# A change to a kernel

A Trainium2 kernel in raw Bass. Each change is traced through the code before it is run; then its result is given, and at the end why.

## The inputs

From the reference program:

~~~python
kernel_name = 'mk_vit_tower_d1_tok_img768_r4_e8acd8'
~~~

The reference program's inputs, by name, type and shape:

~~~text
x: float32 [64, 3, 224, 224]
L0_tok_freq_weight_h: float32 [16]
L0_tok_freq_weight_w: float32 [9]
L0_tok_proj_w: float32 [192, 432]
L0_tok_proj_b: float32 [192]
L0_tok_cls_token: float32 [1, 1, 192]
L0_tok_position_embeddings: float32 [1, 197, 192]
L0_attn_A_re: float32 [192, 64]
L0_attn_A_im: float32 [192, 64]
L0_attn_B_mat: float32 [192, 64]
L0_attn_C_mat: float32 [192, 64]
L0_attn_delta: float32 [192]
L0_ffn_router_w: float32 [192, 8]
L0_ffn_w_gate: float32 [8, 192, 192]
L0_ffn_w_up: float32 [8, 192, 192]
L0_ffn_w_down: float32 [8, 192, 192]
L0_ffn_ws_gate: float32 [192, 768]
L0_ffn_ws_up: float32 [192, 768]
L0_ffn_ws_down: float32 [768, 192]
L0_ffn_sg_w: float32 [192, 1]
L0_ffn_sg_b: float32 [1]
~~~

## The kernel

This version passes the check below. Parts that the changes do not touch are left out, as marked.

~~~python
from contextlib import ExitStack
import numpy as np
import concourse.bass as bass
from concourse import mybir
F32 = mybir.dt.float32
F16 = mybir.dt.float16
U32 = mybir.dt.uint32
ALU = mybir.AluOpType
ACT = mybir.ActivationFunctionType
B, C, IMG, P = 64, 3, 224, 16
SIDE = IMG // P
NPATCH = SIDE * SIDE
HALF = NPATCH // 2
SEQ = NPATCH + 1
D = 192
# ... lines 16 to 19 left out
NST = 64
E, HE, HS = 8, 192, 768
# ... lines 22 to 39 left out
RW = SKIP + 1 + HALF + TC
# ... lines 41 to 43 left out
BT, NT = 512, 4
LAST_NT = 3
NBLK = NTOK // BT + 1
CLASS_TILE = LAST_NT - 1
NSH = HS // 128
# ... lines 49 to 51 left out
W_EXPERT = 4 * HE + 2 * D
W_COLS = W_SHARED + E * W_EXPERT
UNIT = BT
# ... lines 55 to 62 left out
NU = 60
NLATE = 5
NOW = NBLK - NLATE
PACE = [5, 5, 4] * ((NBLK - 1) // 3) + [8]
XR = 8
# ... lines 68 to 74 stand in the diff
        for s in range(P):
            q = ((-r) % P, (-s) % P)
            if q == (r, s):
                selfs.append((r, s))
            elif (r, s) < q:
                pairs.append(((r, s), q))
    first = [p for p, _ in pairs] + selfs[:2]
    second = [q for _, q in pairs] + selfs[:2]
# ... lines 83 to 137 left out
def clear_corners(nc, tile, done):
    for first, last, width in ((32, 64, TC - 32), (64, HALF, TC - 64)):
        nc.vector.memset(tile[first:last, :, :, width:TC], 0.0).then_inc(done, 1)
def load_toeplitz(queue, pairs, tile, n, landed):
    at, step = n * CG * RW, (2 * RW, CG // 2)
    for first, last, width in BANDS:
        queue.dma_start(tile[first:last, :, :, 0:width].rearrange("p q c t w -> p (q c) (t w)"),
                        bass.AP(pairs.tensor, at + 2 * (SKIP + 1 + first),
                                [(2, last - first), step, (1, 2 * width)])).then_inc(landed, 16)
    queue.dma_start(tile[HALF:HALF + 1].rearrange("p q c t w -> p (q c) (t w)"),
                    bass.AP(pairs.tensor, at + 2 * SKIP, [(RW * D, 1), step, (1, 2 * TC)])).then_inc(landed, 16)
def embed(nc, io, outer, u, area, taps, pairs, resid, cls, consts, early_in, corners, row_out, yc, uc, k0, spare, weights):
    with ExitStack() as ctx:
        def sb(name, shape, dt=F32):
            return ctx.enter_context(nc.sbuf_tensor(name, shape, dt))
        def sem(name):
            return outer.enter_context(nc.semaphore(name))
# ... lines 155 to 207 left out
        s = {name: sem(name) for name in names}
        x_in = [sem(f"x_in{i}") for i in range(NSLOT)]
        e_in = [sem(f"e_in{i}") for i in range(2)]
# ... lines 211 to 384 left out
        def tensor(pe):
# ... lines 386 to 395 left out
            def tap_products(g, m):
                half, n = divmod((g - KG) * GI + m, NCG // 2)
                part = slice(half * NST, (half + 1) * NST)
# ... lines 399 to 441 left out
            def step(ins):
                n[0] += 1
                ins.then_inc(s["vector_done"], 1)
                dve.wait_ge(s["vector_done"], n[0])
# ... lines 446 to 627 left out
        return {"sync": sync, "tensor": tensor, "scalar": scalar, "gpsimd": gpsimd, "vector": vector, "sems": s,
                "class_rows": class_rows, "class_products": class_products, "rows_stored": rows_stored}
def mix(nc, outer, embedded, u, area, pairs, early_in, corners, row_out, spare, io, weights):
    with ExitStack() as ctx:
        def sb(name, shape, dt=F32):
            return ctx.enter_context(nc.sbuf_tensor(name, shape, dt))
        def sem(name):
            return outer.enter_context(nc.semaphore(name))
# ... lines 636 to 642 left out
        t_in = [sem(f"t_in{i}") for i in range(NTAP)]
        conv0, conv1, y0, y1 = (sem(n) for n in ("conv0", "conv1", "y0", "y1"))
        u_ready, out_done = embedded["sems"]["u_ready"], embedded["sems"]["out_done"]
        def channel(n, q, c):
            return n // HG * DH + q * DQ + n % HG * CQ + c
        def sync(sp):
            def load(n):
                if n < HG:
                    load_toeplitz(sp, pairs, early[n % NEARLY], n, early_in[n % NEARLY])
                else:
                    load_toeplitz(sp, pairs, t[n % NTAP], n, t_in[n % NTAP])
# ... lines 654 to 666 left out
        def tensor(pe):
            pe.wait_ge(u_ready, NG + 1)
            pe.wait_ge(out_done, 16 * 2)
            for n in range(NCG):
# ... lines 671 to 683 left out
                for bank, done in enumerate((conv0, conv1)):
# ... lines 685 to 695 left out
                    last.then_inc(done, 1)
# ... lines 697 to 727 left out
        def done(queue):
# ... lines 729 to 740 left out
def load_weights(queue, io, weights, n):
    at, width = weight_pieces()[n]
    queue.dma_start(weights["stage"][n % 2][:, 0:width], io["w_all"][:, at:at + width]).then_inc(weights["in"][n % 2], 16)
def load_constants(nc, io, ctx):
    def sb(name, shape, dt=F32):
        return ctx.enter_context(nc.sbuf_tensor(name, shape, dt))
    k = {"w_r": sb("wrf", [128, 2, E + 1]),
# ... lines 748 to 753 left out
         "in": ctx.enter_context(nc.semaphore("const_in"))}
    return k
def feed_forward(nc, io, embedded, mixing, sums, row_out, weights, resid, cls, routed, parts, out, consts):
    with ExitStack() as ctx:
        t = {"w": [ctx.enter_context(nc.sbuf_tensor(f"ffn_w_{n}", [128, W_COLS], F16)) for n in ("hi", "lo")],
             "ident": consts["ident"],
             "units": ctx.enter_context(nc.sbuf_tensor("units", [128, 2, NU], U32)),
             "expert": ctx.enter_context(nc.sbuf_tensor("expert", [128, NU], F32)),
             "pairs": ctx.enter_context(nc.sbuf_tensor("pairs", [128, 1], U32)),
             "xt": [ctx.enter_context(nc.sbuf_tensor(f"xt{i}", [128, 3, BT], F16)) for i in range(XR)],
# ... lines 764 to 770 stand in the diff
        block = ctx.enter_context(nc.Block())
# ... lines 772 to 832 left out
def shared_expert(nc, io, outer, sems, t, mixing, row_out, weights, resid, cls, routed, out, consts):
    with ExitStack() as ctx:
        def sb(name, shape, dt=F32):
            return ctx.enter_context(nc.sbuf_tensor(name, shape, dt))
        def sem(name):
            return outer.enter_context(nc.semaphore(name))
# ... lines 839 to 843 left out
        ones = sb("ones", [128, 128], F16)
# ... lines 845 to 853 left out
        stage = weights["stage"]
# ... lines 855 to 890 left out
        over = stage[0][:, table_at:table_at + E * NBLK].rearrange("p (e b) -> p e b", e=E)
        units = sb("units_of", [128, E])
        table_at += E * NBLK
        starts = stage[0][:, table_at:table_at + (E + 1) * E].rearrange("p (a e) -> p a e", e=E)
        start = sb("start", [128, E + 1])
        jump = sb("jump", [128, E + 1])
        ge, gj = (stage[1][:, i * NU * (E + 1):(i + 1) * NU * (E + 1)].rearrange("p (u e) -> p u e", u=NU)
# ... lines 898 to 904 stand in the diff
        hf = [sb(f"hf{i}", [128, BT]) for i in range(2)]
# ... lines 906 to 911 left out
        px16 = [psx[:, i].bitcast(F16) for i in range(2)]
# ... lines 913 to 923 stand in the diff
        def schedule(body):
            at = 0
            for p, n in enumerate(PACE):
                body(p, at, n)
                at += n
            assert at == NSH * NOW
        def turn(p):
            return 2 if p and PACE[p - 1] == 4 else 1
        def sync(sp):
            def load(b, q):
                n = patch_tiles(b)
                for half in range(2):
                    at = 1 + half * HALF + b * NT
                    sp.dma_start(hin[q][half * B:(half + 1) * B, 0:n],
                                 resid.rearrange("(b l) d -> b l d", l=SEQ)[:, at:at + n]).then_inc(s[f"rows_in{q}"], 16)
# ... lines 939 to 947 left out
            sp.dma_start(t["class"][:], cls[0:1].to_broadcast([128, D])).then_inc(s["class_in"], 16)
            stage_in(2)
            stage_in(3)
            for b in range(NBLK - 2):
                sp.wait_ge(s["h2_ready"], b + 1)
                load(b + 2, b % 2)
                if b + 2 == NBLK - 1:
                    sp.dma_start(hin[b % 2][:, CLASS_TILE], cls[1:2].to_broadcast([128, D])).then_inc(s["class_in"], 16)
# ... lines 956 to 961 left out
            sp.wait_ge(s["units_ready"], 1)
# ... lines 963 to 972 left out
            for q in range(NR):
                sp.wait_ge(s[f"sent{q}"], 32 * sum(tiles(b) for b in range(q, NBLK, NR)))
        def tensor(pe):
            def transposes(b, nt):
                pe.wait_ge(s["xlo_ready"], b + 1)
                for c in range(3):
                    if c == 2 and b:
                        pe.wait_ge(s["ranks_read"], b)
# ... lines 981 to 983 left out
                    if c:
                        last.then_inc(s["xt_ps"], 1)
            def router(b, nt):
                pe.wait_ge(s["xt_0"], b + 1)
                pe.wait_ge(s["xt_a"], b + 1)
# ... lines 989 to 994 left out
                last.then_inc(s["lg_ps"], 1)
# ... lines 996 to 1004 left out
            def up(c):
                b, m = divmod(c, NSH)
                if c >= 2:
                    pe.wait_ge(s["hf_ready"], c - 1)
                for k, (ps, done) in enumerate(((psg, "g_ps"), (psu, "u_ps"))):
# ... lines 1010 to 1014 left out
                    last.then_inc(s[done], 1)
            def down(c):
                b, m = divmod(c, NSH)
                pe.wait_ge(s["hl_ready"], c + 1)
                for t in range(NT):
                    if m == 0 and t % 2 == 0 and b:
                        pe.wait_ge(s["out_ready"], 2 * (b - 1) + t // 2 + 1)
# ... lines 1022 to 1028 left out
                last.then_inc(s["down"], 1)
# ... lines 1030 to 1035 left out
            def body(p, at, n):
                for i in range(n):
                    c = at + i
                    up(c)
                    if i == turn(p):
                        ranks(p)
                    if c == 2:
                        pe.wait_ge(s["stage_lo"], 4)
                    if c >= 2:
                        down(c - 2)
                    if i == 2 and p + 1 < NBLK:
                        transposes(p + 1, tiles(p + 1))
                    if i == 3 and p + 1 < NBLK:
                        router(p + 1, tiles(p + 1))
# ... lines 1050 to 1052 left out
        def scalar(act):
# ... lines 1054 to 1104 left out
            def body(p, at, n):
                r = p + 1
                for i in range(n):
                    c = at + i
                    silu(c)
                    if c:
                        high(c - 1)
                    if i == 0 and r < NBLK:
                        normal(r, tiles(r))
                        x_high(r, tiles(r))
                    if i == 1:
                        tanh(p, tiles(p))
                    if i == 2 and r < NBLK:
                        x_out(r, tiles(r))
                    if i == 3 and staged_at(p):
                        stage_high(staged_at(p))
            schedule(body)
            high(NSH * NOW - 1)
        def gpsimd(pool):
# ... lines 1124 to 1144 left out
            def send(b, t):
                q = b % NR
                if t == 0:
                    pool.wait_ge(s["slots_ready"], b + 1)
                    if b == NBLK - 1:
                        pool.wait_ge(s["near"], 16 * E)
                    if b:
                        pool.wait_ge(s["carried"], b)
                    nc.gpsimd.tensor_tensor(carry[:], eps[:, 0], eps[:, 0], ALU.add).then_inc(s["carried"], 1)
                for k in range(2):
                    nc.gpsimd.indirect_dma_start(
                        out=routed[:, :], out_offset=bass.IndirectOffsetOnAxis(ap=slot[q][:, k, t:t + 1], axis=0),
                        in_=rows_w[q][:, t, :], in_offset=None, bounds_check=XROWS - 1,
                        oob_is_err=False).then_inc(s[f"sent{q}"], 16)
# ... lines 1159 to 1162 left out
            def body(p, at, n):
                a = p + 2
                if p == FILLED:
                    pool.wait_ge(s["stage_lo"], len(pieces))
                    nc.gpsimd.memset(fill.bitcast(F32), 0.0).then_inc(s["fill_ready"], 1)
                send(p, 0)
                send(p, 1)
                if a < NBLK:
                    rstd(a, tiles(a))
                send(p, 2)
                if a < NBLK:
                    x_low(a, tiles(a))
                if tiles(p) == NT:
                    send(p, 3)
            schedule(body)
        def vector(dve):
# ... lines 1179 to 1181 left out
            nc.vector.tensor_tensor(wr[1][:], wrf[:], wr[0][:], ALU.subtract).then_inc(s["wr_ready"], 1)
# ... lines 1183 to 1204 left out
            def step(ins, b, k):
                ins.then_inc(s["route"], 1)
                dve.wait_ge(s["route"], ROUTE * b + k)
            def logits(b, q, nt):
                dve.wait_ge(s["lg_ps"], b + 1)
# ... lines 1210 to 1216 left out
                nc.vector.tensor_tensor(z[:, 0:nt, 0:1], m8[:, 0:nt, 0:1], m8[:, 0:nt, 1:2],
                                        ALU.subtract).then_inc(s["route"], 1)
# ... lines 1219 to 1234 left out
            def read_ranks(b, nt):
# ... lines 1236 to 1239 left out
                nc.vector.tensor_tensor(base[:], base[:], psx[:, 1, 384 + NT * E:384 + (NT + 1) * E],
                                        ALU.add).then_inc(s["ranks_read"], 1)
                if b == NBLK - 2:
                    dve.wait_ge(s["ranks_read"], b + 1)
                    nc.vector.tensor_copy(base_u[:], base[:]).then_inc(s["units_ready"], 1)
            def slots(b, nt):
                q = b % NR
                dve.wait_ge(s["th_ready"], b + 1)
# ... lines 1248 to 1250 left out
                last.then_inc(s["route"], 1)
# ... lines 1252 to 1261 left out
                dve.wait_ge(s["route"], ROUTE * b + 9)
# ... lines 1263 to 1270 left out
                if b >= NR:
                    dve.wait_ge(s[f"sent{q}"], SENT * (b // NR))
                nc.vector.tensor_copy(slot[q][:, :, 0:nt], slotf[:, :, 0:nt]).then_inc(s["slots_ready"], 1)
            def unit_table():
                k = [1]
                def step(ins):
                    k[0] += 1
                    ins.then_inc(s["table"], 1)
                    dve.wait_ge(s["table"], k[0])
# ... lines 1280 to 1291 left out
                step(nc.vector.tensor_tensor(ge[:], const("unit").unsqueeze(2).to_broadcast(shape),
                                             start[:].unsqueeze(1).to_broadcast(shape), ALU.is_ge))
                step(nc.vector.tensor_tensor(gj[:], ge[:], jump[:].unsqueeze(1).to_broadcast(shape), ALU.mult))
                nc.vector.tensor_reduce(t["expert"][:], ge[:], op=ALU.add, axis=X)
                step(nc.vector.tensor_reduce(rowf[:], gj[:], op=ALU.add, axis=X))
                step(nc.vector.tensor_scalar(t["expert"][:], t["expert"][:], 1.0, None, ALU.subtract))
                nc.vector.scalar_tensor_tensor(out=rowf[:], in0=const("unit"), scalar=float(UNIT), in1=rowf[:],
                                               op0=ALU.mult, op1=ALU.add)
                step(nc.vector.tensor_scalar(colf[:], t["expert"][:], float(E - 1), None, ALU.min))
# ... lines 1301 to 1310 stand in the diff
                dve.wait_ge(s["sg_ready"], c + 1)
                dve.wait_ge(s["u_ps"], c + 1)
                if c >= 2:
                    dve.wait_ge(s["hl_ready"], c - 1)
                nc.vector.scalar_tensor_tensor(out=hf[i][:], in0=psu[:, i], scalar=1.0 / SCALE, in1=sg[i][:],
                                               op0=ALU.mult, op1=ALU.mult).then_inc(s["hf_ready"], 1)
            def low(c):
                dve.wait_ge(s["hh_ready"], c + 1)
                nc.vector.tensor_tensor(hl[c % 2][:], hf[c % 2][:], hh[c % 2][:],
                                        ALU.subtract).then_inc(s["hl_ready"], 1)
            def token_out(b):
                dve.wait_ge(s["down"], NSH * (b + 1))
                for i in range(NT):
# ... lines 1324 to 1327 left out
                    if i % 2:
                        last.then_inc(s["out_ready"], 1)
            nc.vector.tensor_copy(base[:], const("cap")).then_inc(s["table"], 1)
            dve.wait_ge(s["table"], 1)
            def stage_low(n):
# ... lines 1333 to 1335 left out
                nc.vector.scalar_tensor_tensor(out=lo, in0=stage[n % 2][:, 0:width], scalar=SCALE, in1=hi,
                                               op0=ALU.mult, op1=ALU.subtract).then_inc(s["stage_lo"], 1)
# ... lines 1338 to 1344 left out
            def body(p, at, n):
                r = p + 1
                for i in range(n):
                    c = at + i
                    hidden(c)
                    if i == turn(p):
                        read_ranks(p, tiles(p))
                    if c:
                        low(c - 1)
                    if c % NSH == 1 and c > NSH:
                        token_out(c // NSH - 1)
                    if i == 0 and p and staged_at(p - 1):
                        stage_low(staged_at(p - 1))
                    if i == 0 and p and PACE[p - 1] == 4:
                        logits(p, p % 2, tiles(p))
                    if i == turn(p):
                        slots(p, tiles(p))
                    if i == n - 2 and r + 1 < NBLK:
                        add(r + 1, (r + 1) % 2, tiles(r + 1))
                    if i == 4 and r < NBLK:
                        logits(r, r % 2, tiles(r))
                    if i == 3 and p == FILLED + 1:
                        dve.wait_ge(s["fill_ready"], 1)
                        nc.vector.tensor_copy(fill[:, :, XW // 2:XW // 2 + 1],
                                              ids[:, NBLK * NT:(NBLK + 1) * NT].unsqueeze(2)
                                              ).then_inc(s["fill_ready"], 1)
                    if i == 3 and r == NBLK:
                        unit_table()
# ... lines 1373 to 1376 left out
def routed_experts(nc, outer, sems, t, weights, routed, parts):
    with ExitStack() as ctx:
        def sb(name, shape, dt=F32):
            return ctx.enter_context(nc.sbuf_tensor("unit_" + name, shape, dt))
# ... lines 1381 to 1384 left out
        gates = [sb(f"gates{i}", [128, NT]) for i in range(RY)]
        span = sb("span", [128, NT])
# ... lines 1387 to 1398 stand in the diff
        y = [sb(f"yu{i}", [128, NT, D]) for i in range(RY)]
# ... lines 1400 to 1402 left out
        ctx.enter_context(nc.psum_tensor("u_unused", [128, 3, 512], F32))
        pso = ctx.enter_context(nc.psum_tensor("u_out", [128, 2, 512], F32))
        names = ("x_in0", "x_in1", "x_in2", "x_in3", "w_in0", "w_in1", "w_in2", "w_in3", "parts_ready", "meta", "g_ps", "u_ps", "c_ps", "sg0_ready",
# ... lines 1406 to 1427 stand in the diff
        def wait(eng, name, value):
            if not (isinstance(value, int) and value <= 0):
# ... lines 1430 to 1437 stand in the diff
                sp.dma_start(words[:, bass.ds(i * NT, NT)],
                             routed[bass.ds(at, UNIT), XW // 2:RX // 2].rearrange("(t p) d -> p t d", p=128)
                             ).then_inc(s[f"w_in{k}"], 16)
            schedule(n, sp, load)
            return n
        def tensor(pe):
            n = pairs(nc.tensor, pe)
            pe.wait_ge(sems["ranks_read"], NBLK)
            def up(i, k, landed):
                col = table(nc.tensor, 1, i)
                pe.wait_ge(s[f"x_in{k}"], landed)
                x = xt[k]
                wait(pe, "h0_ready", i)
                wait(pe, "h1_ready", i)
                pe.wait_ge(sems["ranks_read"], NBLK)
                for k, (ps, done) in enumerate(((psg, "g_ps"), (psu, "u_ps"), (psc, "c_ps"))):
# ... lines 1454 to 1458 left out
                    last.then_inc(s[done], 1)
            def down(i, q):
                col = table(nc.tensor, 1, i)
                wait(pe, "y_d", i)
                wait(pe, "y_a", i)
                pe.wait_ge(s["h0l_ready"], i + 1)
                pe.wait_ge(s["h1l_ready"], i + 1)
                pe.wait_ge(sems["ranks_read"], NBLK)
                prods = ((h0h, 0, 4 * HE), (h0h, 1, 4 * HE), (h0l, 0, 4 * HE), (h1s, 0, 4 * HE + D),
                         (h1s, 1, 4 * HE + D))
                for k in range(NT):
                    o = pso[:, k // 2, (k % 2) * D:(k % 2 + 1) * D]
                    for m, (h, part, off) in enumerate(prods):
                        last = nc.tensor.matmul(o, h[q][:, k * 128:(k + 1) * 128],
# ... lines 1473 to 1479 stand in the diff
                if not (isinstance(i, int) and i == 0):
                    down(i - 1, 1 - q)
            schedule(n, pe, body)
            down(last_unit(n)[0], 1)
            return n
# ... lines 1485 to 1499 stand in the diff
                act.wait_ge(s["c_ps"], i + 1)
                wait(act, "h1_ready", i)
                nc.scalar.activation(sg1[S], psc[0:H1], ACT.Silu, scale=1.0 / SCALE).then_inc(s["sg1_ready"], 1)
                act.wait_ge(s["h0_ready"], i + 1)
                wait(act, "down", i - 1)
                nc.scalar.copy(h0h[q][:], h0[q][:]).then_inc(s["h0h_ready"], 1)
# ... lines 1506 to 1526 stand in the diff
                        out=parts[:, :], out_offset=bass.IndirectOffsetOnAxis(ap=token[r][:, k:k + 1], axis=0),
                        in_=y[r][:, k, :], in_offset=None, bounds_check=2 * NTOK - 1,
                        oob_is_err=False).then_inc(s[f"sent{r}"], 16)
# ... lines 1530 to 1545 stand in the diff
                nc.vector.scalar_tensor_tensor(out=shift[:].unsqueeze(2), in0=first, scalar=expert,
                                               in1=span[:].unsqueeze(2), op0=ALU.is_equal,
                                               op1=ALU.mult).then_inc(s["parts_ready"], 1)
                nc.vector.scalar_tensor_tensor(out=gate1[:].unsqueeze(2), in0=first, scalar=expert,
                                               in1=word[:, :, 2:3].bitcast(F32), op0=ALU.is_equal,
                                               op1=ALU.mult).then_inc(s["parts_ready"], 1)
                dve.wait_ge(s["parts_ready"], 2 * i + 2)
                wait(dve, f"sent{r}", emptied)
                wait(dve, "y_a", i - 1)
# ... lines 1555 to 1562 stand in the diff
                for k in range(2):
                    last = nc.vector.tensor_scalar(y[r][:, k], pso[:, 0, k * D:(k + 1) * D], gates[r][:, k:k + 1], None,
# ... lines 1565 to 1571 stand in the diff
                nc.vector.scalar_tensor_tensor(out=h0[q][:], in0=psu[:], scalar=1.0 / SCALE, in1=sg0[:], op0=ALU.mult,
                                               op1=ALU.mult).then_inc(s["h0_ready"], 1)
                dve.wait_ge(s["sg1_ready"], i + 1)
                nc.vector.scalar_tensor_tensor(out=h1[q][S], in0=psc[S], scalar=1.0 / SCALE, in1=sg1[S],
                                               op0=ALU.mult, op1=ALU.mult).then_inc(s["h1_ready"], 1)
                dve.wait_ge(s["h0h_ready"], i + 1)
                nc.vector.tensor_tensor(h0l[q][:], h0[q][:], h0h[q][:], ALU.subtract).then_inc(s["h0l_ready"], 1)
# ... lines 1579 to 1590 stand in the diff
        def sb(name, shape, dt=F32):
            return ctx.enter_context(nc.sbuf_tensor("end_" + name, shape, dt))
        def sem(name):
            return outer.enter_context(nc.semaphore("e_" + name))
        RING, BEHIND = 5, 3
        wa, wb, wd = shared_weights(t)
        xt, alpha = t["xt"], t["alpha"]
        y = [sb(f"part{i}", [128, 2, NT, D]) for i in range(RING - 1)]
        sb("gap", [128, 40])
        sg = [weights["stage"][0][:, i * BT:(i + 1) * BT] for i in range(2)]
        hf = [weights["stage"][1][:, i * BT:(i + 1) * BT] for i in range(2)]
        hh = [sb(f"hh{i}", [128, BT], F16) for i in range(2)]
        hl = [sb(f"hl{i}", [128, BT], F16) for i in range(2)]
        y.append(sb(f"part{RING - 1}", [128, 2, NT, D]))
        psg = ctx.enter_context(nc.psum_tensor("end_gate", [128, 2, 512], F32))
        psu = ctx.enter_context(nc.psum_tensor("end_up", [128, 2, 512], F32))
        ctx.enter_context(nc.psum_tensor("end_unused", [128, 2, 512], F32))
        pso = ctx.enter_context(nc.psum_tensor("end_out", [128, 2, 512], F32))
        y_in = [sem(f"y_in{i}") for i in range(RING)]
# ... lines 1610 to 1616 stand in the diff
            j, m = divmod(c, NSH)
            return NOW + j, m, tiles(NOW + j)
# ... lines 1619 to 1628 stand in the diff
                for k in range(2):
                    at = k * NTOK + b * BT
                    sp.dma_start(y[i][:, k, 0:n], parts[at:at + n * 128].rearrange("(p t) d -> p t d", t=n)
                                 ).then_inc(y_in[i], 16)
                    if b == LAST:
                        at = k * NTOK + CLASS_ROW
                        sp.dma_start(y[i][0:B, k, CLASS_TILE], parts[at:at + B]).then_inc(y_in[i], 16)
# ... lines 1636 to 1643 left out
            for b in range(NBLK):
                if b >= BEHIND:
                    store(b - BEHIND)
                if b >= RING:
                    sp.wait_ge(stored[(b - RING) % BEHIND], 32 * ((b - RING) // BEHIND + 1))
                load(b)
# ... lines 1650 to 1652 left out
                sp.wait_ge(stored[i], 32 * len(range(i, NBLK, BEHIND)) + (16 if i == LAST % BEHIND else 0))
        def tensor(pe, rounds):
# ... lines 1655 to 1661 stand in the diff
                    for a, (wt, x) in enumerate(prods):
                        last = nc.tensor.matmul(ps[:, c % 2, 0:nt * 128], wt[:, k, cols],
                                                xt[b % XR][:, x, 0:nt * 128], start=(a == 0), stop=(a == 4))
# ... lines 1665 to 1677 stand in the diff
                        last = nc.tensor.matmul(o, hx[c % 2][:, k * 128:(k + 1) * 128], wd[i][:, m],
                                                start=(a == 0 and m == 0 and k % 2 == 0),
                                                stop=(a == 2 and m == NSH - 1), skip_group_check=True)
                last.then_inc(down_ps, 1)
            for c in range(CHUNKS + 2):
                if c < CHUNKS:
                    up(c)
                if c >= 2:
                    down(c - 2)
        def scalar(act):
# ... lines 1688 to 1703 stand in the diff
                i, n = b % RING, patch_tiles(b)
                pool.wait_ge(y_in[i], 32 * (b // RING + 1) + (32 if b == LAST else 0))
# ... lines 1706 to 1708 left out
                                        ALU.add).then_inc(pair_added, 1)
# ... lines 1710 to 1728 stand in the diff
                        out=sums, in0=halves(pso[:, i // 2, (i % 2) * D:(i % 2 + 1) * D]),
                        scalar=alpha[b % XR][:, i:i + 1], in1=sums, op0=ALU.mult, op1=ALU.add)
                    if i % 2 or i == tiles(b) - 1:
                        last.then_inc(out_ready, 1)
            def combine(b):
# ... lines 1734 to 1740 stand in the diff
                total = tile_halves(y[i][:, 0, 0:n])
                nc.vector.tensor_tensor(total, block_sums(t, b), total, ALU.add).then_inc(all_added, 1)
            done = 0
# ... lines 1744 to 1757 left out
def build(nc, io, out):
    taps = nc.dram_tensor("taps", (D, RW), F32, kind="Internal").ap()
    pairs = nc.dram_tensor("tap_pairs", (D // 2, RW, 2), F32, kind="Internal").ap()
# ... lines 1761 to 1764 left out
    with ExitStack() as outer:
# ... lines 1766 to 1768 left out
        weights = {"stage": [outer.enter_context(nc.sbuf_tensor(f"stage{i}", [128, W_EXPERT], F32)) for i in range(2)],
                   "in": [outer.enter_context(nc.semaphore(f"stage_in{i}")) for i in range(2)]}
# ... lines 1771 to 1782 left out
def constants():
# ... lines 1784 to 1789 left out
    iota = np.broadcast_to(np.arange(E, dtype=np.float32), (128, NT, E))
    row = np.arange(128)[:, None]
    slot = row * NT + np.arange(NT)[None]
    last = np.concatenate([row * CLASS_TILE + np.arange(CLASS_TILE)[None], CLASS_TILE * 128 + row, 0 * row], 1)
    ids = [b * BT + slot for b in range(NBLK - 1)] + [(NBLK - 1) * BT + last, NOWHERE + 0 * slot]
    return {"fa": fa, "fx": fx, "signs": signs, "iota": np.ascontiguousarray(iota),
            "ids": np.concatenate(ids, 1).astype(np.uint32), "ctab": table_constants(),
# ... lines 1797 to 1803 stand in the diff
        at += width
    return fields, at
def table_constants():
    fields, total = table_fields()
    t = np.zeros((128, total), np.float32)
    valid = np.ones((128, 2, NT), np.float32)
    valid[B:, 1, CLASS_TILE] = 0.0
    far = (1.0 - valid) * XROWS
# ... lines 1812 to 1818 stand in the diff
def layout(inputs):
    g = {k.replace("L0_", ""): np.asarray(v) for k, v in inputs.items()}
    first, second, _, rest = pixel_fold()
    x = g["x"].reshape(B, C, SIDE, P, SIDE, P).transpose(1, 3, 5, 0, 2, 4).reshape(C, P * P, NG, GT)
# ... lines 1823 to 1872 left out
~~~

## The check

Each version is built for the chip and then run in the instruction-level simulator with its race detector on. The run must end, and the outputs must be finite and agree with the reference within bounds. A version can fail by a data race, a semaphore race, a deadlock, NaN or inf, wrong values, a read of memory that it has not written, or a refusal by the build. The simulator fills memory that was never written with NaN and refuses most reads of bytes that still belong to an earlier tile.

## Change 1, to the kernel above

~~~diff
--- before.py
+++ after.py
@@ -68,7 +68,7 @@
 MAX_UNITS = 2 * NTOK // UNIT + E
 MIN_UNITS = -(-2 * NTOK // UNIT)
 STRAIGHT = MIN_UNITS - 2
-RY = 3
+RY, RL = 6, 4
 def pixel_fold():
     pairs, selfs = [], []
     for r in range(P):
@@ -764,7 +764,8 @@
              "alpha": [ctx.enter_context(nc.sbuf_tensor(f"alpha{i}", [128, NT], F32)) for i in range(XR)],
              "sums": sums, "class": ctx.enter_context(nc.sbuf_tensor("class_sums", [128, D], F32))}
         sems = {name: ctx.enter_context(nc.semaphore(name)) for name in
-                ("units_ready", "ranks_read", "out_ready", "sent0", "sent1", "sent2", "r_sent0", "r_sent1", "r_sent2", "r_y_a", "r_y_d", "r_turn")}
+                ("g_ps", "u_ps", "sg_ready", "hf_ready", "hh_ready", "hl_ready", "down",
+                 "units_ready", "ranks_read", "out_ready", "sent0", "sent1", "sent2", *(f"r_sent{i}" for i in range(RY)), "r_y_a", "r_y_d", "r_turn")}
         shared = shared_expert(nc, io, ctx, sems, t, mixing, row_out, weights, resid, cls, routed, out, consts)
         experts = routed_experts(nc, ctx, sems, t, weights, routed, parts)
         end = finish(nc, ctx, sems, t, weights, parts, out)
@@ -898,7 +899,7 @@
                   for i in range(2))
         rowf = sb("rowf", [128, NU])
         colf = sb("colf", [128, NU])
-        pairs2 = sb("pairs2", [128, NU // 2])
+        pairs2 = sb("pairs2", [128, NU // RL])
         pairf = sb("pairf", [128, 1])
         sg = [sb(f"sg{i}", [128, BT]) for i in range(2)]
         hin = [sb(f"hin{i}", [128, NT, D]) for i in range(2)]
@@ -913,11 +914,10 @@
         names = ("class_in", "oh_ready", "rank_ps", "slots_ready", "last_block",
                  "carried", "table", "fill_ready", "fillers", "near", "stage_hi", "stage_lo", "wrf_hi", "wr_ready", "memsets",
                  "rows_in0", "rows_in1", "h2_ready", "stats_ready", "mv_ready", "nm_ready", "ve_ready", "rs_ready", "nb_ready", "xn_ready",
-                 "xhi_ready", "xlo_ready", "xt_ps", "xt_0", "xt_a", "lg_ps", "route", "th_ready",
-                 "g_ps", "u_ps", "sg_ready", "hf_ready",
-                 "hh_ready", "hl_ready", "down")
+                 "xhi_ready", "xlo_ready", "xt_ps", "xt_0", "xt_a", "lg_ps", "route", "th_ready")
         s = {name: sem("b_" + name) for name in names}
-        s.update((name, sems[name]) for name in ("units_ready", "ranks_read", "out_ready", "sent0", "sent1", "sent2"))
+        s.update((name, sems[name]) for name in ("g_ps", "u_ps", "sg_ready", "hf_ready", "hh_ready", "hl_ready", "down",
+                                                 "units_ready", "ranks_read", "out_ready", "sent0", "sent1", "sent2"))
         ROUTE = 10
         FILLED = NBLK - 5
         SENT = 32 * NT
@@ -1301,10 +1301,10 @@
                 step(nc.vector.tensor_scalar(colf[:], colf[:], float(W_EXPERT), float(W_SHARED), ALU.mult, ALU.add))
                 nc.vector.tensor_copy(t["units"][:, 0], rowf[:]).then_inc(s["units_ready"], 1)
                 nc.vector.tensor_copy(t["units"][:, 1], colf[:]).then_inc(s["units_ready"], 1)
-                step(nc.vector.tensor_tensor(pairs2[:], start[:, E:E + 1].to_broadcast([128, NU // 2]),
+                step(nc.vector.tensor_tensor(pairs2[:], start[:, E:E + 1].to_broadcast([128, NU // RL]),
                                              const("even"), ALU.is_gt))
                 step(nc.vector.tensor_reduce(pairf[:], pairs2[:], op=ALU.add, axis=X))
-                step(nc.vector.tensor_scalar(pairf[:], pairf[:], float(STRAIGHT // 2), None, ALU.subtract))
+                step(nc.vector.tensor_scalar(pairf[:], pairf[:], float(STRAIGHT // RL), None, ALU.subtract))
                 nc.vector.tensor_copy(t["pairs"][:], pairf[:]).then_inc(s["units_ready"], 1)
             def hidden(c):
                 i = c % 2
@@ -1387,12 +1387,12 @@
         shift = sb("shift", [128, NT])
         gate1 = sb("gate_part", [128, NT])
         token = [sb(f"token{i}", [128, NT], U32) for i in range(RY)]
-        XB = 4
+        XB = RL
         xt = [sb(f"xtu{i}", [128, 3, UNIT], F16) for i in range(XB)]
         words = sb("words", [128, NU * NT, 4], U32)
         sg0, sg1 = (weights["stage"][0][:, i * UNIT:(i + 1) * UNIT] for i in range(2))
         h0 = [sb(f"h0_{i}", [128, UNIT]) for i in range(2)]
-        h1 = [sb(f"h1_{i}", [128, UNIT]) for i in range(2)]
+        h1 = [weights["stage"][1][:, i * UNIT:(i + 1) * UNIT] for i in range(2)]
         h0h = [sb(f"h0h{i}", [128, UNIT], F16) for i in range(2)]
         h0l = [sb(f"h0l{i}", [128, UNIT], F16) for i in range(2)]
         h1s = [sb(f"h1s{i}", [128, UNIT], F16) for i in range(2)]
@@ -1406,22 +1406,23 @@
                  "sg1_ready", "h0_ready", "h1_ready", "h0h_ready", "h0l_ready", "h1h_ready", "h1l_ready", "down",
                  "const_ready")
         s = {name: outer.enter_context(nc.semaphore("r_" + name)) for name in names}
-        s.update((name, sems["r_" + name]) for name in ("sent0", "sent1", "sent2", "y_a", "y_d", "turn"))
-        def place(i, q):
-            return (i + 2) % RY if isinstance(i, int) else q
+        s.update((name, sems["r_" + name]) for name in (*(f"sent{i}" for i in range(RY)), "y_a", "y_d", "turn"))
+        FIRST_TURN = (STRAIGHT - 1) // RY
+        def place(i):
+            return (i - STRAIGHT + RL) % RY
         def pairs(eng, queue):
             queue.wait_ge(sems["units_ready"], 4)
-            return eng.value_load(t["pairs"][0:1, 0:1], min_val=(MIN_UNITS - STRAIGHT) // 2,
-                                  max_val=(MAX_UNITS + 1 - STRAIGHT) // 2)
+            return eng.value_load(t["pairs"][0:1, 0:1], min_val=-(-(MIN_UNITS - STRAIGHT) // RL),
+                                  max_val=-(-(MAX_UNITS - STRAIGHT) // RL))
         def schedule(n, eng, body):
             for i in range(STRAIGHT):
-                body(i, i % 2, i % XB, 16 * (i // XB + 1), 64 * ((i - 1) // RY))
+                body(i, i % 2, i % XB, 16 * (i // XB + 1), place(i - 1), 64 * ((i - 1) // RY))
             with eng.Fori(0, n) as j:
-                for i in range(2):
-                    body(2 * j + (STRAIGHT + i), i, i, 16 * j + 16 * (STRAIGHT // XB + 1),
-                         64 * j + 64 * ((STRAIGHT - 1) // RY + i))
+                for i in range(RL):
+                    body(RL * j + (STRAIGHT + i), i % 2, i, 16 * j + 16 * (STRAIGHT // XB + 1), (i - 1) % RL,
+                         64 * j + 64 * ((STRAIGHT - 1) // RY + (i > 0)))
         def last_unit(n):
-            return 2 * n + (STRAIGHT - 1), 64 * n + 64 * ((STRAIGHT - 1) // RY)
+            return RL * n + (STRAIGHT - 1), RL - 1, 64 * n + 64 * ((STRAIGHT - 1) // RY)
         def table(eng, row, i):
             lo, hi = ((0, XROWS - UNIT), (W_SHARED, W_SHARED + (E - 1) * W_EXPERT))[row]
             return eng.value_load(t["units"][0:1, row, bass.ds(i, 1)], min_val=lo, max_val=hi)
@@ -1430,8 +1431,8 @@
                 eng.wait_ge(s[name], value)
         def sync(sp):
             n = pairs(nc.sync, sp)
-            def load(i, q, k, landed, emptied):
-                wait(sp, "h1_ready", i - (XB if isinstance(i, int) else 2) + 1)
+            def load(i, q, k, landed, r, emptied):
+                wait(sp, "h1_ready", i - XB + 1)
                 at = table(nc.sync, 0, i)
                 sp.dma_start_transpose(xt[k][:], routed[bass.ds(at, UNIT), 0:XW // 2].bitcast(F16)
                                        ).then_inc(s[f"x_in{k}"], 16)
@@ -1473,7 +1474,7 @@
                                                 w[part][:, bass.ds(col + off, D)],
                                                 start=(m == 0 and k % 2 == 0), stop=(m == 4), skip_group_check=True)
                 last.then_inc(s["down"], 1)
-            def body(i, q, k, landed, emptied):
+            def body(i, q, k, landed, r, emptied):
                 up(i, k, landed)
                 if isinstance(i, int) and i == 0:
                     pe.wait_ge(sems["out_ready"], 2 * NOW)
@@ -1485,15 +1486,14 @@
         def scalar(act):
             n = pairs(nc.scalar, act)
             S = slice(128 - H1, 128)
-            def y_out(i, q, emptied):
-                r = place(i, q)
+            def y_out(i, r, emptied):
                 act.wait_ge(s["down"], i + 1)
                 wait(act, f"sent{r}", emptied)
                 act.wait_ge(s["meta"], i + 1)
                 for k in range(2, NT):
                     last = nc.scalar.mul(y[r][:, k], pso[:, 1, (k - 2) * D:(k - 1) * D], gates[r][:, k:k + 1])
                 last.then_inc(s["y_a"], 1)
-            def body(i, q, k, landed, emptied):
+            def body(i, q, k, landed, r, emptied):
                 act.wait_ge(s["g_ps"], i + 1)
                 wait(act, "h0_ready", i)
                 nc.scalar.activation(sg0[:], psg[:], ACT.Silu, scale=1.0 / SCALE).then_inc(s["sg0_ready"], 1)
@@ -1506,21 +1506,20 @@
                 act.wait_ge(s["h1_ready"], i + 1)
                 nc.scalar.copy(h1s[q][S], h1[q][S]).then_inc(s["h1h_ready"], 1)
                 if not (isinstance(i, int) and i == 0):
-                    y_out(i - 1, 1 - q, emptied)
+                    y_out(i - 1, r, emptied)
             schedule(n, act, body)
-            unit, emptied = last_unit(n)
-            y_out(unit, 1, emptied)
+            unit, r, emptied = last_unit(n)
+            y_out(unit, r, emptied)
         def gpsimd(pool):
             n = pairs(nc.gpsimd, pool)
-            def send(i, q, turn):
-                r = place(i, q)
+            def send(i, r, turn):
                 pool.wait_ge(s["meta"], i + 1)
                 pool.wait_ge(s["y_a"], i + 1)
                 pool.wait_ge(s["y_d"], i + 1)
                 if not isinstance(i, int):
                     pool.wait_ge(s["turn"], turn)
                 if not isinstance(i, int) or i == STRAIGHT - 2:
-                    done = 32 if not isinstance(i, int) else 64 * (STRAIGHT // RY) - 32
+                    done = 64 // RL if not isinstance(i, int) else 64 * FIRST_TURN
                     nc.gpsimd.tensor_tensor(carry[:], const[:], const[:], ALU.add).then_inc(s["turn"], done)
                 for k in range(NT):
                     nc.gpsimd.indirect_dma_start(
@@ -1530,16 +1529,15 @@
             nc.gpsimd.memset(const[:], 0.0).then_inc(s["const_ready"], 1)
             nc.gpsimd.memset(span[:], float(NTOK)).then_inc(s["const_ready"], 1)
             pool.wait_ge(s["const_ready"], 2)
-            def body(i, q, k, landed, emptied):
+            def body(i, q, k, landed, r, emptied):
                 if not (isinstance(i, int) and i == 0):
-                    send(i - 1, 1 - q, emptied + 32 * (1 - q))
+                    send(i - 1, r, emptied - 64 * (k > 0) + 64 // RL * k)
             schedule(n, pool, body)
-            send(last_unit(n)[0], 1, last_unit(n)[1] + 32)
+            send(*last_unit(n))
         def vector(dve):
             n = pairs(nc.vector, dve)
             S = slice(128 - H1, 128)
-            def meta(i, q, emptied):
-                r = place(i, q)
+            def meta(i, r, emptied):
                 word = words[:, bass.ds(i * NT, NT)]
                 first = word[:, :, 1:2].bitcast(F32)
                 expert = t["expert"][:, bass.ds(i, 1)]
@@ -1555,8 +1553,7 @@
                 nc.vector.tensor_tensor(token[r][:].unsqueeze(2), shift[:].unsqueeze(2), word[:, :, 0:1], ALU.add)
                 nc.vector.tensor_tensor(gates[r][:].unsqueeze(2), gate1[:].unsqueeze(2), word[:, :, 3:4].bitcast(F32),
                                         ALU.add).then_inc(s["meta"], 1)
-            def y_out(i, q, emptied):
-                r = place(i, q)
+            def y_out(i, r, emptied):
                 dve.wait_ge(s["down"], i + 1)
                 wait(dve, f"sent{r}", emptied)
                 dve.wait_ge(s["meta"], i + 1)
@@ -1565,7 +1562,7 @@
                                                    ALU.mult)
                 last.then_inc(s["y_d"], 1)
             dve.wait_ge(s["const_ready"], 2)
-            def body(i, q, k, landed, emptied):
+            def body(i, q, k, landed, r, emptied):
                 dve.wait_ge(s[f"w_in{k}"], landed)
                 dve.wait_ge(s["sg0_ready"], i + 1)
                 dve.wait_ge(s["u_ps"], i + 1)
@@ -1579,12 +1576,12 @@
                 dve.wait_ge(s["h1h_ready"], i + 1)
                 nc.vector.tensor_tensor(h1s[q][0:H1], h1[q][S], h1s[q][S], ALU.subtract).then_inc(s["h1l_ready"], 1)
                 if not (isinstance(i, int) and i == 0):
-                    meta(i - 1, 1 - q, emptied)
-                    y_out(i - 1, 1 - q, emptied)
+                    meta(i - 1, r, emptied)
+                    y_out(i - 1, r, emptied)
             schedule(n, dve, body)
-            unit, emptied = last_unit(n)
-            meta(unit, 1, emptied)
-            y_out(unit, 1, emptied)
+            unit, r, emptied = last_unit(n)
+            meta(unit, r, emptied)
+            y_out(unit, r, emptied)
         return {"sync": sync, "tensor": tensor, "scalar": scalar, "gpsimd": gpsimd, "vector": vector}
 def finish(nc, outer, sems, t, weights, parts, out):
     with ExitStack() as ctx:
@@ -1610,7 +1607,8 @@
         stored = [sem(f"stored{i}") for i in range(BEHIND)]
         pair_added, all_added = sem("pair_added"), sem("all_added")
         g_ps, u_ps, sg_ready, hf_ready, hh_ready, hl_ready, down_ps, out_ready = (
-            sem(n) for n in ("g_ps", "u_ps", "sg_ready", "hf_ready", "hh_ready", "hl_ready", "down_ps", "out_ready"))
+            sems[n] for n in ("g_ps", "u_ps", "sg_ready", "hf_ready", "hh_ready", "hl_ready", "down", "out_ready"))
+        DONE = NSH * NOW
         CHUNKS = NSH * NLATE
         FIRST_COMBINED = 6
         def place(c):
@@ -1619,10 +1617,10 @@
         LAST = NBLK - 1
         CLASS_ROW = LAST * BT + CLASS_TILE * 128
         def sync(sp, rounds):
-            for q in range(2):
-                sp.wait_ge(sems[f"r_sent{q}"], 64 * rounds + 64 * (STRAIGHT // RY))
-            sp.wait_ge(sems["r_turn"], 64 * rounds + 64 * (STRAIGHT // RY))
-            sp.wait_ge(sems["r_sent2"], 64 * (STRAIGHT // RY))
+            for q in range(RY):
+                rounds_of = 64 * rounds if q < RL else 0
+                sp.wait_ge(sems[f"r_sent{q}"], rounds_of + 64 * (STRAIGHT // RY))
+            sp.wait_ge(sems["r_turn"], 64 * rounds + 64 * ((STRAIGHT - 1) // RY) + 64 // RL)
             images = out[0:NTOK].rearrange("(b l) d -> b l d", l=SEQ)
             def load(b):
                 i, n = b % RING, patch_tiles(b)
@@ -1655,7 +1653,7 @@
             def up(c):
                 b, m, nt = place(c)
                 if c >= 2:
-                    pe.wait_ge(hf_ready, c - 1)
+                    pe.wait_ge(hf_ready, DONE + c - 1)
                 for k, (ps, done) in enumerate(((psg, g_ps), (psu, u_ps))):
                     cols = slice(m * 128, (m + 1) * 128)
                     prods = ((wa[0], 0), (wa[1], 0), (wa[0], 2), (wb[0], 1), (wb[1], 1))
@@ -1665,13 +1663,13 @@
                     last.then_inc(done, 1)
             def down(c):
                 b, m, nt = place(c)
-                pe.wait_ge(hl_ready, c + 1)
+                pe.wait_ge(hl_ready, DONE + c + 1)
                 if c == 0:
-                    pe.wait_ge(sems["r_y_d"], 2 * rounds + STRAIGHT)
-                    pe.wait_ge(sems["r_y_a"], 2 * rounds + STRAIGHT)
+                    pe.wait_ge(sems["r_y_d"], RL * rounds + STRAIGHT)
+                    pe.wait_ge(sems["r_y_a"], RL * rounds + STRAIGHT)
                 for k in range(nt):
                     if m == 0 and k % 2 == 0 and c:
-                        pe.wait_ge(out_ready, 2 * (b - NOW - 1) + k // 2 + 1)
+                        pe.wait_ge(out_ready, 2 * (b - 1) + k // 2 + 1)
                     o = pso[:, k // 2, (k % 2) * D:(k % 2 + 1) * D]
                     prods = ((hh, 0), (hh, 1), (hl, 0))
                     for a, (hx, i) in enumerate(prods):
@@ -1688,16 +1686,16 @@
             for c in range(CHUNKS + 1):
                 if c < CHUNKS:
                     n = place(c)[2] * 128
-                    act.wait_ge(g_ps, c + 1)
+                    act.wait_ge(g_ps, DONE + c + 1)
                     if c >= 2:
-                        act.wait_ge(hf_ready, c - 1)
+                        act.wait_ge(hf_ready, DONE + c - 1)
                     nc.scalar.activation(sg[c % 2][:, 0:n], psg[:, c % 2, 0:n], ACT.Silu,
                                          scale=1.0 / SCALE).then_inc(sg_ready, 1)
                 if c >= 1:
                     n = place(c - 1)[2] * 128
-                    act.wait_ge(hf_ready, c)
+                    act.wait_ge(hf_ready, DONE + c)
                     if c >= 3:
-                        act.wait_ge(down_ps, c - 2)
+                        act.wait_ge(down_ps, DONE + c - 2)
                     nc.scalar.copy(hh[(c - 1) % 2][:, 0:n], hf[(c - 1) % 2][:, 0:n]).then_inc(hh_ready, 1)
         def gpsimd(pool):
             for b in range(NBLK):
@@ -1710,19 +1708,19 @@
         def vector(dve):
             def hidden(c):
                 i, n = c % 2, place(c)[2] * 128
-                dve.wait_ge(sg_ready, c + 1)
-                dve.wait_ge(u_ps, c + 1)
+                dve.wait_ge(sg_ready, DONE + c + 1)
+                dve.wait_ge(u_ps, DONE + c + 1)
                 if c >= 2:
-                    dve.wait_ge(hl_ready, c - 1)
+                    dve.wait_ge(hl_ready, DONE + c - 1)
                 nc.vector.scalar_tensor_tensor(out=hf[i][:, 0:n], in0=psu[:, i, 0:n], scalar=1.0 / SCALE,
                                                in1=sg[i][:, 0:n], op0=ALU.mult, op1=ALU.mult).then_inc(hf_ready, 1)
             def low(c):
                 i, n = c % 2, place(c)[2] * 128
-                dve.wait_ge(hh_ready, c + 1)
+                dve.wait_ge(hh_ready, DONE + c + 1)
                 nc.vector.tensor_tensor(hl[i][:, 0:n], hf[i][:, 0:n], hh[i][:, 0:n],
                                         ALU.subtract).then_inc(hl_ready, 1)
             def token_out(b):
-                dve.wait_ge(down_ps, NSH * (b - NOW + 1))
+                dve.wait_ge(down_ps, NSH * (b + 1))
                 for i in range(tiles(b)):
                     sums = tile_sums(t, b, i)
                     last = nc.vector.scalar_tensor_tensor(
@@ -1734,7 +1732,7 @@
                 i = b % RING
                 dve.wait_ge(pair_added, b + 1)
                 if b >= NOW:
-                    dve.wait_ge(out_ready, 2 * (b - NOW + 1))
+                    dve.wait_ge(out_ready, 2 * (b + 1))
                 n = patch_tiles(b)
                 if b == LAST:
                     nc.vector.tensor_tensor(y[i][0:B, 0, n], t["class"][0:B], y[i][0:B, 0, n], ALU.add)
@@ -1797,7 +1795,7 @@
             "ident": np.eye(128, dtype=np.float16), "tri": np.triu(np.ones((128, 128)), 1).astype(np.float16)}
 def table_fields():
     widths = (("valid", 2 * NT), ("far", 2 * NT), ("cap", E), ("starts", E + 1), ("thr", NBLK), ("unit", NU),
-              ("below", (E + 1) * E), ("even", NU // 2))
+              ("below", (E + 1) * E), ("even", NU // RL))
     fields, at = {}, 0
     for name, width in widths:
         fields[name] = (at, width)
@@ -1812,7 +1810,7 @@
     valid[:, 1, LAST_NT:] = 0.0
     values = {"valid": valid.reshape(128, -1), "far": far.reshape(128, -1), "cap": np.arange(E) * CAP,
               "starts": np.r_[0, np.full(E, CAP)], "thr": np.arange(NBLK) * UNIT, "unit": np.arange(NU),
-              "below": np.tril(np.ones((E + 1, E)), -1).reshape(-1), "even": 2 * np.arange(NU // 2)}
+              "below": np.tril(np.ones((E + 1, E)), -1).reshape(-1), "even": RL * np.arange(NU // RL)}
     for name, (at, width) in fields.items():
         t[:, at:at + width] = values[name]
     return t
~~~

### Trace

1. Hunks in order.
- Constants: `RY` 3→6, new `RL` 4.
- Feed-forward semaphores: seven shared-expert names are lifted out, and `r_sent` gets six.
- `pairs2` is `NU // RL` wide.
- Shared-expert names come from `sems`.
- Unit table: `even` and `STRAIGHT // RL`.
- Routed buffers: `gates`, `token`, `y` become six each. `h1` moves into `stage[1]`. `XB = RL`.
- `place`, `pairs`, `schedule`, `last_unit`: four units per trip, and `r` is passed explicitly.
- Bodies of all five engines take `r`; in scalar, gpsimd and vector it replaces `place(i, q)`. Pool `turn` counts change.
- `finish`: waits on six `r_sent`, offsets by `DONE`, `out_ready` by absolute block, `RL * rounds`.
- Constant table: `even`.

2. Numbers. NTOK is 64·197 = 12608, NBLK 25, NOW 20, DONE 120. MAX_UNITS is 49+8 = 57, MIN_UNITS 50, STRAIGHT 48. The loop count is at least ceil(2/4) = 1 and at most ceil(9/4) = 3, so units reach index 59, and `NU = 60` holds them. `even` is 0,4..56; for 50 units the count is 13, minus 12 gives 1; for 57 it is 15−12 = 3. This agrees with the bounds.

3. Do straight slots meet loop slots? `place(i)` is (i−44)%6: unit 0→4, 1→5, 2→0, 5→3, 44→0, 46→2, 47→3. Loop trip j, i=0 handles unit 47+4j with r=(−1)%4=3. i=1 handles unit 48+4j in slot 0. The hand-over fits.

4. `emptied`. Unit 47, slot 3: earlier users 5,11..41 are seven, 448; code gives 64·7. Unit 48, slot 0: users 2..44 are eight, 512; code gives 448+64. Unit 51: 64+448 = 512, users 5..47 are eight. Last: 64n+448 is right. The final waits are 64·rounds+512 for slots 0–3 and 512 for 4 and 5; each has eight straight users. They are exact.

5. `turn`. At unit 46, `FIRST_TURN` = 7 gives 448. Unit 47 waits 448, then adds 16. Unit 48 waits 512−64+16 = 464, unit 49 480, unit 50 496, unit 51 512. `last_unit` gives 64n+448. The finish waits 64n+448+16, which is the final value.

6. `x_in`: unit 48+4j+k uses slot k for the (13+j)th time, landed 16j+208. The load waits `h1_ready` ≥ i−3, so unit i−4, the previous user, is over, and `up` of it too through `c_ps`. Good.

7. `DONE` offsets. The shared part leaves `g_ps`, `u_ps`, `hf`, `hh`, `hl`, `down` at 120 and `out_ready` at 40. Finish c=0 waits `g_ps` ≥ 121. Block 21 tile 0 waits `out_ready` ≥ 41, met by block 20's first increment. Block 24 has 3 tiles and increments at i=1 and i=2, so `2 * (b + 1)` = 50 is met. Each semaphore keeps one incrementing engine.

8. `h1` in `stage[1]`: 2·512 columns of 1152. `ge` and `gj` lived there, used by Vector long before. Finish's `hf` is the same range, written by Vector. The last ACT read of `h1` is `nc.scalar.copy(h1s[q][S], h1[q][S])`, and Vector has waited `h1h_ready` i+1 before its subtract. Ordered. The weight staging in `stage[1]` ended before `stage_lo` reached its total. Where `fill` lies is in left-out lines.

9. Padding units: rounding up to a multiple of 4 gives up to three units beyond `start[E]`, where rounding to 2 gave one. Are their `routed` rows inside XROWS and filled? XROWS, CAP and the filler DMAs are in left-out lines, so this stays open as a secondary risk.

10. The sizes changed, so which bytes do the next phase's buffers share? `routed_experts` and `finish` each open an `ExitStack` that closes on return, so both start at the same base after `t`. Bytes per partition, with s for the small tensors (gates 96, token 96, span, shift, gate_part 48, plus a few unseen such as `carry` and `const`).
- Routed after the change: `xt` 4·3072 = 12288, `words` 3840, `h0` 4096, `h0h` 2048, `h0l` 2048, `h1s` 2048. Sum 26368, so `y[0]` is s+26368..s+29440 and `y[1]` follows.
- Before, `h1` added 4096, so `y[0]` began above 30464.
- Finish: `part0..3` are 4·6144 = 24576, `gap` 160, `hh` 24736..26784, `hl` 26784..28832, `part4` 28832..34976.

11. Before the change `hh` and `hl` ended at 28832, below `y[0]`; only `part` buffers covered `y`, and these are loaded by SP after all `r_sent` waits. Now, with s a few hundred, `hl` lies on `y[0]`. Only s ≥ 2464 would avoid it, which needs a large tensor in four unseen lines.

12. Is the write of `hl` ordered after the DMA read of `y[0]`? The last slot-0 unit is 4n+44; its four `indirect_dma_start` with `in_=y[r][:, k, :]` raise `r_sent0` to 64n+512. Who waits for that value?
- Vector's last `y_out` waits `sent3` ≥ 64n+448, i.e. unit 4n+43, and its preceding ones wait slots 0,1,2 at the counts before their own sends.
- Pool's `turn` says only that the carry op ran, not that a DMA landed.
- PE's finish `down` waits `r_y_d` and `r_y_a`, compute only.
- Only SP's finish waits `r_sent0` at its full value.

Vector's `low(0)` waits `hh_ready`, and `hidden(0)` waits `sg_ready` and `u_ps`; none passes through SP. `combine` waits `pair_added`, which follows SP's loads, but `FIRST_COMBINED = 6` suggests it starts only after the first chunks (the driving loop is left out). The Trainium skill's DMA page says only the full completion semaphore shows a DMA finished. So the `hl[0]` write and the `y[0]` read by DMA are unordered.

13. Space: y grows 9216, small tensors 96, `h1` gives back 4096; net about 5.2 KB in this phase. The total cannot be formed, since the shared phase is partly unseen.

14. Weighing. The counting is consistent for slots, turns and offsets, so no deadlock or semaphore race is in view. The foremost fault is step 12: `hh`/`hl` of `finish` over routed `y[0]` whose sends may be in flight, a data race on every schedule as far as ordering goes. It rests on stack allocation and small unseen tensors. The padding rows are second. The forecast is a data race.

Verdict before the run: it fails with a data race (chance of passing: 36 in 100).

### Result

The version failed with a data race.

~~~text
RaceCondition: Single-core race (core 0)
WRITE(end_hl0) without proper synchronization with prior op READ(unit_yu0) that updates r_sent0 to 528, but this WRITE only waited on r_sent0 >= 512. The prior op is SDMA packets on SWDGE queue 0 (qPoolDynamic) engines 0,1,2,3,4,5,6,7,8,9,10,11,12,13,14,15 (#390 on engine 0).
Prior Instruction I-18869 :  PL DMACopy out=[dt.float32@parts_set:[[192, 25216], [1, 192]]] in=[dt.float32@unit_yu0_set:[[768, 128], [1, 192]], dt.uint32@unit_token0_set:[[4, 128], [1, 1]], R[Pool_val_25215_18867]] queue=qPoolDynamic mode=Copy oob_is_err=False cce_op=AluOpType.bypass single_packet=False ant_dge_precooked=False  update:S[r_sent0]+=16
Current Instruction I-23654 : DVE TensorTensor wait:S[hh_ready]>=121 out=[dt.float16@end_hl0_set:[[512, 128], [1, 512]]] in=[dt.float32@stage1_set:[[1152, 128], [1, 512]], dt.float16@end_hh0_set:[[512, 128], [1, 512]]] op=AluOpType.subtract  update:S[hl_ready]++1
~~~

## Trying a fix

Step 12 found it. With one round, the last slot-0 unit, 48, raises `r_sent0` from 512 through 528 to 576 while `end_hl0` overwrites `unit_yu0`; Vector had waited only for 512. `hh` and `hl` must lie below `y[0]`, clear of bytes that DMA still reads.

~~~diff
--- before.py
+++ after.py
@@ -1593,5 +1593,5 @@
         wa, wb, wd = shared_weights(t)
         xt, alpha = t["xt"], t["alpha"]
-        y = [sb(f"part{i}", [128, 2, NT, D]) for i in range(RING - 1)]
+        y = [sb(f"part{i}", [128, 2, NT, D]) for i in range(RING - 2)]
         sb("gap", [128, 40])
         sg = [weights["stage"][0][:, i * BT:(i + 1) * BT] for i in range(2)]
@@ -1599,5 +1599,5 @@
         hh = [sb(f"hh{i}", [128, BT], F16) for i in range(2)]
         hl = [sb(f"hl{i}", [128, BT], F16) for i in range(2)]
-        y.append(sb(f"part{RING - 1}", [128, 2, NT, D]))
+        y += [sb(f"part{i}", [128, 2, NT, D]) for i in range(RING - 2, RING)]
         psg = ctx.enter_context(nc.psum_tensor("end_gate", [128, 2, 512], F32))
         psu = ctx.enter_context(nc.psum_tensor("end_up", [128, 2, 512], F32))
~~~

`hh` and `hl` now span bytes 18592 to 22688, below `y[0]` and over `h0`, `h0h` and perhaps `h0l`, whose compute accesses are ordered through `down`, `g_ps`, `hf_ready` and `hh_ready`. The moved parts are loaded after every `r_sent` wait. The total stays 34976 bytes and no count changes. The small-tensor size rests on left-out lines but has wide room. A later fault in the padding units or the offsets may still show; a pass is likely. Chance of passing: 83 in 100.

The patched version passed the check.

The pass confirms the placement. The patch cures the fault: no routed DMA still in flight reads bytes under `hh` or `hl`. It gives up neither an overlap nor a part of the change, adds no wait and leaves the 34976 bytes as they were. The `h0l` overlap stays a guess about left-out tensors, and the patched version was not run on a chip.

## Why change 1 failed

By the Trainium skill's DMA page, only the full completion increment shows that a DMA has finished. Before the change the same wait was missing, but `h1` kept `y[0]` above `hl`, and the `part` buffers that lay on `y` were loaded after SP's waits.

A chip has the same unordered overlap, so a late read could send `hl` bytes to `parts`; the failing version was not run on a chip.

The trace in hindsight. The forecast was right, and by the real cause. Steps 10 to 12 decided it and hold.

Step 11 rested on the guess that the unseen small tensors keep s under 2464 bytes. The message settles this for its own pair: for `end_hl0` to touch `unit_yu0`, s must be below 27808−26368 = 1440. Step 14 puts `hh` on `y[0]` as well; that needs s below 26784−26368 = 416, which the message does not settle.

Step 12's view of `combine` rested on a left-out driving loop, and the finding needs it: a `combine` ahead of `low(0)` on Vector would have put the write behind SP's `r_sent0` wait, through `pair_added`. The message settles the point, since it says that the write waited only on `r_sent0 >= 512`.

Step 9's doubt about padding units stays open in part. The patched version passed with that code unchanged, but one round means 50 to 52 real units, so at most two padding units ran.

To carry over. When a phase's buffers grow, shrink or move, recompute the byte offsets against the next phase on the same stack. For each buffer that the next phase writes there, check that the write is ordered after the earlier phase's accesses to those bytes. Where such an access is by a DMA, a wait for that DMA's full completion count, either the writing engine's own wait or one on another engine that orders it, puts a compute engine's write behind it.
